# A change to a kernel

A Trainium2 kernel in Tile for eight cores. Each change is traced through the code before it is run; then its result is given, and at the end why.

## The inputs

From the reference program:

~~~python
kernel_name = 'mk_sandwich_d1_jaxref_r8_426251'
~~~

The reference program's inputs, by name, type and shape, before any split over the cores:

~~~text
L0_attn_x: bfloat16 [32, 256, 128]
L0_attn_Wq: bfloat16 [128, 128]
L0_attn_bq: bfloat16 [128]
L0_attn_Wk: bfloat16 [128, 128]
L0_attn_bk: bfloat16 [128]
L0_attn_Wv: bfloat16 [128, 128]
L0_attn_bv: bfloat16 [128]
L0_attn_Wo: bfloat16 [128, 128]
L0_attn_bo: bfloat16 [128]
L0_attn_gamma: bfloat16 [128]
L0_attn_beta: bfloat16 [128]
L0_ffn_gate_w: bfloat16 [8, 128]
L0_ffn_w_gate: bfloat16 [8, 512, 128]
L0_ffn_w_up: bfloat16 [8, 512, 128]
L0_ffn_w_down: bfloat16 [8, 128, 512]
~~~

## The kernel

This version passes the check below.

~~~python
import numpy as np
from concourse import mybir
AF = mybir.ActivationFunctionType
ALU = mybir.AluOpType
f32 = mybir.dt.float32
bf = mybir.dt.bfloat16
X = mybir.AxisListType.X
P = 128
NB = 4
S = 256
D = 128
H = 16
E = 8
EPS = 1e-5
ALL8 = ("core_a", "core_b", "hbm")
RG = [list(range(8))]
def input_shard_spec():
    return {
        "L0_attn_x": (ALL8, None, None),
        "L0_ffn_w_gate": (ALL8, None, None),
        "L0_ffn_w_up": (ALL8, None, None),
        "L0_ffn_w_down": (ALL8, None, None),
    }
def _constants():
    pos = np.arange(S, dtype=np.float32)[:, None]
    div = np.exp(np.arange(0, D, 2, dtype=np.float32) * (-np.log(10000.0) / D)).astype(np.float32)
    pe = np.zeros((S, D), np.float32)
    pe[:, 0::2] = np.sin(pos * div)
    pe[:, 1::2] = np.cos(pos * div)
    pe = pe.reshape(P, 2, D)
    peT = pe.transpose(2, 1, 0).reshape(P, S)
    ident = np.eye(P, dtype=np.float32)
    q = np.arange(P)
    msk = (((q[:, None] % 32) // 8) == np.arange(4)[None, :]).astype(np.float32)
    sgn = np.where(q < 32, 1.0, -1.0).astype(np.float32)[:, None]
    ini = np.where(q < 32, 0.0, 65.0).astype(np.float32)[:, None]
    first = np.concatenate([ident, peT, msk, sgn, ini], axis=1).astype(np.float32)
    iota = np.broadcast_to(np.arange(1, 65, dtype=np.float32)[:, None], (64, E)).reshape(1, 512)
    iota = np.broadcast_to(iota, (P, 512))
    second = np.concatenate([pe.reshape(P, S), iota], axis=1).astype(np.float32)
    return np.ascontiguousarray(first), np.ascontiguousarray(second)
def kernel(tc, ins, outs):
    nc = tc.nc
    V, A, G, T = nc.vector, nc.scalar, nc.gpsimd, nc.tensor
    x_d = ins["L0_attn_x"]
    out_d = outs[0]
    c1, c2 = _constants()
    c1_d = nc.inline_tensor(c1, name="consts1")
    c2_d = nc.inline_tensor(c2, name="consts2")
    from contextlib import ExitStack
    with ExitStack() as es:
        cp = es.enter_context(tc.sbuf_pool(name="cp", bufs=1))
        wp = es.enter_context(tc.sbuf_pool(name="wp", bufs=2))
        psc = es.enter_context(tc.psum_pool(name="psc", bufs=2))
        pbk = es.enter_context(tc.psum_pool(name="pbk", bufs=1))
        halves = []
        for i in range(4):
            bank = pbk.tile([P, 512], f32, name=f"bank{i}")
            halves += [bank[:, 0:256], bank[:, 256:512]]
        turn = {}
        def mmt(ring, dtype=f32):
            i = turn.get(ring, 0)
            turn[ring] = i + 1
            h = halves[ring[i % len(ring)]]
            return h if dtype == f32 else h.bitcast(dtype)
        R_PV = (0, 1)
        R_PU = (2, 3)
        R_PRE = (4, 5)
        R_CH = (4, 5)
        R_RT = (6, 7)
        R_GT = (0, 1, 2, 3)
        R_PY = (6, 7, 4, 5)
        xs = [cp.tile([P, 2, D], bf, name=f"x{b}") for b in range(NB)]
        cst = cp.tile([P, 390], f32, name="cst")
        cst2 = cp.tile([P, 768], f32, name="cst2")
        wqkvo = cp.tile([P, 4, D], bf, name="wqkvo")
        bcg = cp.tile([P, 3, D], bf, name="bcg")
        bcol = cp.tile([P, 4], bf, name="bcol")
        gw = cp.tile([E, D], bf, name="gw")
        wex = cp.tile([P, 3, 512], bf, name="wex")
        def ldx(eng, b):
            eng.dma_start(out=xs[b][:].rearrange("p j d -> p (j d)"),
                          in_=x_d[b, :, :].rearrange("(p j) d -> p (j d)", j=2))
        def ldw(eng, i):
            eng.dma_start(out=wqkvo[:, i, :], in_=ins["L0_attn_" + ("Wq", "Wk", "Wv", "Wo")[i]][:, :])
        def ldb(eng, i):
            with nc.allow_non_contiguous_dma(reason="bias column"):
                eng.dma_start(out=bcol[:, i:i + 1], in_=ins["L0_attn_" + ("bq", "bk", "bv")[i]][:].unsqueeze(1))
        ldx(nc.sync, 0)
        nc.scalar.dma_start(out=cst[:], in_=c1_d[:, :])
        ldw(nc.sync, 0)
        ldw(nc.scalar, 1)
        ldb(nc.sync, 0)
        ldb(nc.scalar, 1)
        ldw(nc.sync, 2)
        ldx(nc.sync, 1)
        ldx(nc.sync, 2)
        ldx(nc.sync, 3)
        ldb(nc.sync, 2)
        ldw(nc.sync, 3)
        nc.sync.dma_start(out=cst2[:], in_=c2_d[:, :])
        for i, n in enumerate(("gamma", "beta", "bo")):
            nc.sync.dma_start(out=bcg[:, i, :], in_=ins["L0_attn_" + n][:].partition_broadcast(P))
        nc.sync.dma_start(out=wex[:, 0, :], in_=ins["L0_ffn_w_gate"][0].rearrange("(p i) d -> p (i d)", i=4))
        nc.sync.dma_start(out=wex[:, 1, :], in_=ins["L0_ffn_w_up"][0].rearrange("(p i) d -> p (i d)", i=4))
        nc.sync.dma_start(out=wex[:, 2, :], in_=ins["L0_ffn_w_down"][0])
        nc.sync.dma_start(out=gw[:], in_=ins["L0_ffn_gate_w"][:, :])
        idf = cst[:, 0:128]
        peT = cst[:, 128:384]
        kmsk = cst[:, 384:388]
        sgn = cst[:, 388:389]
        ini = cst[:, 389:390]
        pe = cst2[:, 0:256].rearrange("p (j d) -> p j d", j=2)
        epst = cp.tile([P, 1], f32, name="epst")
        V.memset(epst[:], EPS)
        mhalf = cp.tile([P, 8], f32, name="mhalf")
        G.memset(mhalf[:], -0.5)
        ones = cp.tile([64, P], f32, name="ones")
        G.memset(ones[:], 1.0)
        bcol32 = cp.tile([P, 2], f32, name="bcol32")
        wo32 = cp.tile([P, D], f32, name="wo32")
        gb = cp.tile([P, 2, D], f32, name="gb")
        idb = cp.tile([P, P], bf, name="idb")
        iota = cp.tile([P, 64, E], bf, name="iota")
        pe2 = cp.tile([P, 2, D], f32, name="pe2")
        bvb = cp.tile([P, P], bf, name="bvb")
        bo2 = cp.tile([P, D], f32, name="bo2")
        gwT = cp.tile([P, E], f32, name="gwT")
        def consts_a():
            G.tensor_copy(bcol32[:, 0:1], bcol[:, 0:1])
            G.tensor_copy(bcol32[:, 1:2], bcol[:, 1:2])
        def consts_b():
            yield 0
            G.tensor_copy(idb[:], idf)
            G.tensor_copy(bvb[:], bcol[:, 2:3].to_broadcast([P, P]))
            pbo = mmt(R_PRE)
            T.matmul(pbo[:, 0:D], bvb[:], wqkvo[:, 3, :], start=True, stop=True)
            V.tensor_tensor(bo2[:], pbo[:, 0:D], bcg[:, 2, :], op=ALU.add)
            G.tensor_tensor(pe2[:], pe, bo2[:].unsqueeze(1).to_broadcast([P, 2, D]), op=ALU.add)
        def consts_c():
            yield 0
            G.tensor_copy(wo32[:], wqkvo[:, 3, :])
            G.tensor_copy(gb[:], bcg[:, 0:2, :])
            G.tensor_copy(iota[:].rearrange("p j e -> p (j e)"), cst2[:, 256:768])
            pgw = mmt(R_PRE, bf)
            T.transpose(pgw[:, 0:E], gw[:], idb[0:E, 0:E])
            V.tensor_copy(gwT[:], pgw[:, 0:E])
        def rstd_of(mv, n, name, act):
            r = wp.tile([P, n], f32, name=name)
            if act:
                A.activation(r[:], mv[:, :, 1], AF.Ln, bias=epst[:])
                A.activation(r[:], r[:], AF.Exp, scale=-0.5)
            else:
                G.tensor_scalar(r[:], mv[:, :, 1], EPS, None, op0=ALU.add)
                G.tensor_tensor(r[:], r[:], mhalf[:, 0:n], op=ALU.pow)
            return r
        def stats(src, name, act=False):
            n = len(src)
            st = wp.tile([P, n, 6], f32, name=name + "st")
            mv = wp.tile([P, n, 2], f32, name=name + "mv")
            for i, s in enumerate(src):
                V.bn_stats(st[:, i, :], s)
            for i, s in enumerate(src):
                V.bn_aggr(mv[:, i, :], st[:, i, :])
            return mv, rstd_of(mv, n, name + "r", act)
        def neg_mr(mv, r, n, name):
            nm = wp.tile([P, n], f32, name=name)
            V.scalar_tensor_tensor(nm[:], mv[:, :, 0], -1.0, r[:], op0=ALU.mult, op1=ALU.mult)
            return nm
        hres, pvs = [None] * NB, [None] * NB
        vaug = [None] * NB
        for b in range(NB):
            vaug[b] = cp.tile([P, 2, H, 32], bf, name=f"va{b}")
            V.memset(vaug[b][:], 0.0)
            V.memset(vaug[b][:, :, :, 8:9], 1.0)
        qT = [cp.tile([P, S], bf, name=f"q{b}") for b in range(NB)]
        kT = [cp.tile([P, 4, S], bf, name=f"k{b}") for b in range(NB)]
        xn = [cp.tile([P, 2, D], f32, name=f"xn{b}") for b in range(NB)]
        def ln1():
            mv, r = stats([xs[0][:, j, :] for j in range(2)], "l1a", act=False)
            nm = neg_mr(mv, r, 2, "l1an")
            A.activation(xn[0][:, 0, :], xs[0][:, 0, :], AF.Identity, scale=r[:, 0:1], bias=nm[:, 0:1])
            V.tensor_scalar(xn[0][:, 1, :], xs[0][:, 1, :], mv[:, 1, 0:1], r[:, 1:2], op0=ALU.subtract, op1=ALU.mult)
        def ln1b():
            mv, r = stats([xs[b][:, j, :] for b in range(1, NB) for j in range(2)], "l1b")
            nm = neg_mr(mv, r, 6, "l1bn")
            for b in range(1, NB):
                for j in range(2):
                    i = (b - 1) * 2 + j
                    G.tensor_scalar(xn[b][:, j, :], xs[b][:, j, :], r[:, i:i + 1], nm[:, i:i + 1], op0=ALU.mult, op1=ALU.add)
        def resid(b):
            hr = cp.tile([P, 2, D], f32, name=f"hr{b}")
            G.tensor_tensor(hr[:], xn[b][:], pe2[:], op=ALU.add)
            hres[b] = hr
        def pre(b):
            R_PRE = (4, 5, 6, 7) if b == 0 else (4, 5)
            ph = mmt(R_PRE)
            for j in range(2):
                T.transpose(ph[:, j * P:(j + 1) * P], xn[b][:, j, :], idf)
            hT = wp.tile([P, S], bf, name="hT")
            V.tensor_tensor(hT[:], ph[:, 0:S], peT, op=ALU.add)
            yield 1
            pk = mmt(R_PRE)
            T.matmul(pk[:, 0:S], wqkvo[:, 1, :], hT[:], start=True, stop=True)
            pq = mmt(R_PRE)
            T.matmul(pq[:, 0:S], wqkvo[:, 0, :], hT[:], start=True, stop=True)
            if b == 0:
                A.activation(qT[b][:], pq[:, 0:S], AF.Identity, bias=bcol32[:, 0:1])
                for g in range(4):
                    V.tensor_scalar(kT[b][:, g, :], pk[:, 0:S], bcol32[:, 1:2], kmsk[:, g:g + 1], op0=ALU.add, op1=ALU.mult)
            else:
                kc = wp.tile([P, S], bf, name="kc")
                V.tensor_scalar(kc[:], pk[:, 0:S], bcol32[:, 1:2], None, op0=ALU.add)
                V.tensor_scalar(qT[b][:], pq[:, 0:S], bcol32[:, 0:1], None, op0=ALU.add)
                for g in range(4):
                    V.tensor_scalar(kT[b][:, g, :], kc[:], kmsk[:, g:g + 1], None, op0=ALU.mult)
            yield 1
            pv = mmt(R_PRE)
            for j in range(2):
                T.matmul(pv[:, j * D:(j + 1) * D], hT[:, j * P:(j + 1) * P], wqkvo[:, 2, :], start=True, stop=True)
            V.tensor_copy(vaug[b][:, :, :, 0:8], pv[:, 0:S].rearrange("p (j h e) -> p j h e", j=2, h=H))
        scale = float(1.0 / np.sqrt(8.0))
        def run(gen):
            for _ in gen:
                pass
        def scores(i):
            b, g, rp = i // 8, i // 2 % 4, i % 2
            sc = psc.tile([P, 2, 2, S], f32, name="sc", tag="sc")
            for t in range(2):
                for hh in range(2):
                    r = 32 * (2 * rp + hh)
                    T.matmul(sc[:, hh, t, :], kT[b][r:r + 32, g, t * P:(t + 1) * P],
                             qT[b][r:r + 32, :], start=True, stop=True)
            pt = ptp.tile([P, 2, 2, S], bf, name="pt")
            A.activation(pt[:].rearrange("p a t s -> p (a t s)"), sc[:].rearrange("p a t s -> p (a t s)"),
                         AF.Exp, scale=scale)
            return pt
        pvs = {}
        def values(i, pt):
            b, g, rp = i // 8, i // 2 % 4, i % 2
            if rp == 0:
                pvs[i // 2] = mmt(R_PV)
            pv = pvs[i // 2]
            for t in range(2):
                for hh in range(2):
                    r = 2 * rp + hh
                    T.matmul(pv[32 * r:32 * r + 32, :], vaug[b][:, t, 4 * r + g, :], pt[:, hh, t, :],
                             start=(t == 0), stop=(t == 1), skip_group_check=True)
            if rp == 1:
                oU = wp.tile([P, S], f32, name="oU")
                V.tensor_copy(oU[:], pv[:])
                pvs[i // 2] = oU
        def normalise(k):
            b, g = k // 4, k % 4
            oU = pvs[k]
            pu = mmt(R_PU)
            for j in range(2):
                T.transpose(pu[:, j * P:(j + 1) * P], oU[:, j * P:(j + 1) * P], idf)
            puv = pu[:].rearrange("p (j r c) -> p j r c", j=2, r=4)
            rin = wp.tile([P, 2, 4], f32, name="rin")
            V.reciprocal(rin[:], puv[:, :, :, 8])
            V.tensor_tensor(os_[b][:, :, :, g, :], puv[:, :, :, 0:8], rin[:].unsqueeze(3).to_broadcast([P, 2, 4, 8]), op=ALU.mult)
        os_ = [cp.tile([P, 2, 4, 4, 8], f32, name=f"o{b}") for b in range(NB)]
        ptp = es.enter_context(tc.sbuf_pool(name="ptp", bufs=4))
        r2m, zbs, x1 = [None] * NB, [None] * NB, [None] * NB
        logs = [None] * NB
        def chain(b, lg, bi, act=False):
            po = mmt(R_CH)
            for j in range(2):
                T.transpose(po[:, j * P:(j + 1) * P], os_[b][:, j].rearrange("p r g e -> p (r g e)"), idf)
            oT = wp.tile([P, S], f32, name="oT")
            (A.copy if act else V.tensor_copy)(oT[:], po[:, 0:S])
            yield 1
            py = mmt(R_CH)
            for j in range(2):
                T.matmul(py[:, j * D:(j + 1) * D], oT[:, j * P:(j + 1) * P], wo32[:], start=True, stop=True)
            y = wp.tile([P, 2, D], f32, name="y")
            V.tensor_tensor(y[:].rearrange("p j d -> p (j d)"), py[:, 0:S], hres[b][:].rearrange("p j d -> p (j d)"), op=ALU.add)
            mv, r = stats([y[:, j, :] for j in range(2)], "l2", act)
            w = wp.tile([P, 2, D], f32, name="w")
            for j in range(2):
                V.scalar_tensor_tensor(w[:, j, :], y[:, j, :], mv[:, j, 0:1], gb[:, 0, :], op0=ALU.subtract, op1=ALU.mult)
                V.scalar_tensor_tensor(w[:, j, :], w[:, j, :], r[:, j:j + 1], gb[:, 1, :], op0=ALU.mult, op1=ALU.add)
            mv2, r2 = stats([w[:, j, :] for j in range(2)], "l3", act)
            c = cp.tile([P, 2], f32, name=f"c{b}")
            V.tensor_tensor(c[:], mv2[:, :, 0], r2[:], op=ALU.mult)
            r2m[b] = c
            xx = cp.tile([P, 2, D], f32, name=f"x1{b}")
            for j in range(2):
                V.scalar_tensor_tensor(xx[:, j, :], w[:, j, :], r2[:, j:j + 1], xs[b][:, j, :], op0=ALU.mult, op1=ALU.add)
            x1[b] = xx
            mv3, r3 = stats([xx[:, j, :] for j in range(2)], "l4", act)
            z = wp.tile([P, 2, D], f32, name="z")
            for j in range(2):
                V.tensor_scalar(z[:, j, :], xx[:, j, :], mv3[:, j, 0:1], r3[:, j:j + 1], op0=ALU.subtract, op1=ALU.mult)
            zb = cp.tile([P, 2, D], bf, name=f"zb{b}")
            G.tensor_copy(zb[:], z[:])
            zbs[b] = zb
            yield 8
            pz = mmt(R_CH)
            for j in range(2):
                T.transpose(pz[:, j * P:(j + 1) * P], z[:, j, :], idf)
            zT = wp.tile([P, S], f32, name="zT")
            (A.copy if act else V.tensor_copy)(zT[:], pz[:, 0:S])
            yield 1
            pl = mmt(R_CH)
            for j in range(2):
                T.matmul(pl[:, j * E:(j + 1) * E], zT[:, j * P:(j + 1) * P], gwT[:], start=True, stop=True)
            V.tensor_copy(lg[:, :, bi, :], pl[:, 0:2 * E].rearrange("p (j e) -> p j e", j=2))
        affs = [cp.tile([P, 2, 4, E], f32, name=f"aff{i}") for i in range(2)]
        for t in affs:
            G.memset(t[:], 0.0)
        wall = cp.tile([P, 8, 1536], bf, name="wall")
        def weights():
            wT = cp.tile([P, 1536], bf, name="wT")
            for m in range(3):
                pw = mmt(R_RT, bf)
                for i in range(4):
                    src = wex[:, m, i * 128:(i + 1) * 128] if m < 2 else wex[:, m, :].rearrange("p (q i) -> p i q", i=4)[:, i, :]
                    T.transpose(pw[:, i * P:(i + 1) * P], src, idb[:])
                yield 2
                V.tensor_copy(wT[:, m * 512:(m + 1) * 512], pw[:, 0:512])
            with tc.collective(replica_groups=RG, shared_outs=[wall[:]], sems=1) as cc:
                inc = cc.remote_dma_broadcast_einops(wall[:], wT[:], remote_sem=cc.sems[0], repeat="R p f -> S p R f")
                cc.wait_inc(cc.sems[0], inc, acquire=[wall[:]])
        res = {}
        def router(bs, lg, gi):
            n = len(bs)
            m = wp.tile([P, 2, n], f32, name="rm")
            V.tensor_reduce(m[:], lg[:], axis=X, op=ALU.max)
            e = wp.tile([P, 2, n, E], f32, name="re")
            V.tensor_tensor(e[:], lg[:], m[:].unsqueeze(3).to_broadcast([P, 2, n, E]), op=ALU.subtract)
            A.activation(e[:], e[:], AF.Exp)
            V.tensor_reduce(m[:], e[:], axis=X, op=ALU.add)
            V.reciprocal(m[:], m[:])
            aff = affs[gi]
            V.tensor_tensor(aff[:, :, 0:n, :], e[:], m[:].unsqueeze(3).to_broadcast([P, 2, n, E]), op=ALU.mult)
            affb = wp.tile([P, 2, n, E], bf, name="affb")
            G.tensor_copy(affb[:], aff[:, :, 0:n, :])
            yield 2
            pa = mmt(R_RT)
            T.transpose(pa[0:64, 0:P], aff[:].rearrange("p j b e -> p (j b e)"), idf)
            aT = wp.tile([64, P], f32, name="aT")
            V.tensor_copy(aT[:], pa[0:64, 0:P])
            wk = wp.tile([64, P], f32, name="wk")
            m8 = wp.tile([64, 65], f32, name="m8")
            V.memset(m8[:, 0:1], 3.0e38)
            cur = aT
            for it in range(8):
                V.max(m8[:, 1 + 8 * it:9 + 8 * it], cur[:])
                if it < 7:
                    V.match_replace(wk[:], m8[:, 1 + 8 * it:9 + 8 * it], cur[:], -1e30)
                    cur = wk
            mb = wp.tile([32, 65], f32, name="mb")
            V.tensor_copy(mb[:], m8[32:64, ::-1])
            V.tensor_tensor(mb[:], m8[0:32, :], mb[:], op=ALU.min)
            thr = wp.tile([64, 1], f32, name="thr")
            V.tensor_reduce(thr[0:32, :], mb[:], axis=X, op=ALU.max)
            V.tensor_copy(thr[32:64, :], thr[0:32, :])
            msk = wp.tile([64, P], f32, name="msk")
            V.tensor_scalar(msk[:], aT[:], thr[:], sgn[0:64], op0=ALU.is_ge, op1=ALU.mult)
            cum = wp.tile([64, P], f32, name="cum")
            V.tensor_tensor_scan(cum[:], ones[:], msk[:], ini[0:64], op0=ALU.mult, op1=ALU.add)
            posT = wp.tile([64, P], f32, name="posT")
            V.scalar_tensor_tensor(posT[:], aT[:], thr[:], cum[:], op0=ALU.is_ge, op1=ALU.mult)
            yield 9
            pp = mmt(R_RT)
            T.transpose(pp[:, 0:64], posT[:], idf[0:64, 0:64])
            pos = wp.tile([P, 2, 4, E], bf, name="pos")
            V.tensor_copy(pos[:].rearrange("p j b e -> p (j b e)"), pp[:, 0:64])
            xin = cp.tile([P, E, n, 64], bf, name=f"xin{gi}")
            GT = cp.tile([P, 2, E, P], bf, name=f"GT{gi}")
            ohs = {}
            for bi, b in enumerate(bs):
                for j in range(2):
                    oh = ohp.tile([P, 64, E], bf, name="oh")
                    V.tensor_tensor(oh[:], iota[:], pos[:, j, bi, :].unsqueeze(1).to_broadcast([P, 64, E]), op=ALU.is_equal)
                    ohs[b, j] = oh
                for hf in range(2):
                    px = mmt(R_RT)
                    for j in range(2):
                        T.matmul(px[:], zbs[b][:, j, :], ohs[b, j][:, 32 * hf:32 * hf + 32, :].rearrange("p j e -> p (j e)"),
                                 start=(j == 0), stop=(j == 1))
                    (A.copy if hf else V.tensor_copy)(xin[:, :, bi, 32 * hf:32 * hf + 32], px[:].rearrange("p (k e) -> p e k", e=E))
            gs = cp.tile([P, E], f32, name=f"gs{gi}")
            def late():
                pg = mmt(R_GT)
                for bi, b in enumerate(bs):
                    for ee in range(E):
                        for j in range(2):
                            T.matmul(pg[64 * bi:64 * bi + 64, ee:ee + 1], ohs[b, j][:, :, ee], affb[:, j, bi, ee:ee + 1],
                                     start=(j == 0), stop=(j == 1))
                V.tensor_copy(gs[:], pg[:, 0:E])
                for j in range(2):
                    for hf in range(2):
                        pT = mmt(R_GT, bf)
                        for bi, b in enumerate(bs):
                            for e4 in range(4):
                                T.transpose(pT[64 * bi:64 * bi + 64, e4 * P:(e4 + 1) * P], ohs[b, j][:, :, 4 * hf + e4], idb[:])
                        A.copy(GT[:, j, 4 * hf:4 * hf + 4].rearrange("p e s -> p (e s)"), pT[:])
            res[gi] = (xin, GT, gs, late)
        ohp = es.enter_context(tc.sbuf_pool(name="ohp", bufs=8))
        def ffn(bs, xin, GT, gs, late, gi):
            n = len(bs)
            W = n * 64
            ysb = cp.tile([P, E, D], bf, name=f"ysb{gi}")
            py = None
            for ee in range(E):
                if ee == 1:
                    late()
                gu = psc.tile([P, 2, 4, W], f32, name="gu", tag="sc")
                for m in range(2):
                    for i in range(4):
                        T.matmul(gu[:, m, i, :], wall[:, ee, m * 512 + i * 128:m * 512 + (i + 1) * 128],
                                 xin[:, ee].rearrange("p b k -> p (b k)"), start=True, stop=True)
                sg = wp.tile([P, 4, W], bf, name="sg")
                A.activation(sg[:], gu[:, 0], AF.Silu)
                hh = wp.tile([P, 4, W], bf, name="hh")
                V.tensor_tensor(hh[:], sg[:], gu[:, 1], op=ALU.mult)
                if ee % 2 == 0:
                    py = mmt(R_PY)
                for i in range(4):
                    T.matmul(py[0:W, (ee % 2) * D:(ee % 2 + 1) * D], hh[:, i, :], wall[:, ee, 1024 + i * 128:1024 + (i + 1) * 128],
                             start=(i == 0), stop=(i == 3))
                if ee % 2 == 1:
                    V.tensor_tensor(ysb[:, ee - 1:ee + 1, :], py[:].rearrange("p (e d) -> p e d", e=2),
                                    gs[:, ee - 1:ee + 1].unsqueeze(2).to_broadcast([P, 2, D]), op=ALU.mult)
            for bi, b in enumerate(bs):
                pf = mmt(R_PY)
                for j in range(2):
                    for ee in range(E):
                        T.matmul(pf[:, j * D:(j + 1) * D], GT[64 * bi:64 * bi + 64, j, ee, :],
                                 ysb[64 * bi:64 * bi + 64, ee, :], start=(ee == 0), stop=(ee == E - 1))
                mv, r = stats([pf[:, j * D:(j + 1) * D] for j in range(2)], "l5")
                nm = wp.tile([P, 2], f32, name="l5n")
                V.scalar_tensor_tensor(nm[:], mv[:, :, 0], -1.0, r[:], op0=ALU.mult, op1=ALU.mult)
                V.tensor_tensor(nm[:], nm[:], r2m[b][:], op=ALU.subtract)
                vv = wp.tile([P, 2, D], f32, name="vv")
                ob = wp.tile([P, 2, D], bf, name="ob")
                for j in range(2):
                    A.activation(vv[:, j, :], pf[:, j * D:(j + 1) * D], AF.Identity, scale=r[:, j:j + 1], bias=nm[:, j:j + 1])
                V.tensor_tensor(ob[:], vv[:], x1[b][:], op=ALU.add)
                send(b, ob)
        def send(b, ob):
            ev = cp.tile([P, 8, 2 * D], bf, name=f"ev{b}")
            with tc.collective(replica_groups=RG, shared_outs=[ev[:]], sems=1) as cc:
                inc = cc.remote_dma_broadcast_einops(ev[:], ob[:].rearrange("p j d -> p (j d)"), remote_sem=cc.sems[0], repeat="R p f -> S p R f")
                cc.wait_inc(cc.sems[0], inc, acquire=[ev[:]])
            nc.sync.dma_start(out=out_d.rearrange("(r b) (p j) d -> b p r (j d)", b=NB, j=2)[b], in_=ev[:])
        lgA = cp.tile([P, 2, 2, E], f32, name="lgA")
        lgB = cp.tile([P, 2, 2, E], f32, name="lgB")
        dum = wp.tile([P, 1], f32, name="dum")
        A.activation(dum[:], epst[:], AF.Exp)
        consts_a()
        ln1()
        def seq(*gens):
            for g in gens:
                yield from g
        def wait_for(n, g):
            yield n
            yield from g
        tracks = []
        def track(start, *gens):
            tracks.append([start, seq(*gens)])
        def tick(step):
            for tr in tracks:
                if tr[1] is not None and tr[0] <= step:
                    try:
                        tr[0] = step + max(1, next(tr[1]))
                    except StopIteration:
                        tr[1] = None
        def resid_g(b):
            resid(b)
            yield 1
        def finish():
            for tr in tracks:
                if tr[1] is not None:
                    run(tr[1])
        track(2, pre(1))
        track(5, consts_b(), resid_g(0), resid_g(1), resid_g(2), resid_g(3), consts_c())
        track(8, pre(2))
        track(13, pre(3))
        track(10, chain(0, lgA, 0))
        track(12, weights())
        track(18, chain(1, lgA, 1))
        track(29, router([0, 1], lgA, 0))
        track(26, chain(2, lgB, 0))
        ENG = mybir.EngineType
        with tc.manual_schedule(engines={ENG.PE, ENG.Activation}):
            run(pre(0))
            ln1b()
            pts = {0: scores(0)}
            for i in range(33):
                if i + 1 < 32:
                    pts[i + 1] = scores(i + 1)
                if i >= 1:
                    values(i - 1, pts.pop(i - 1))
                if i >= 3 and i % 2 == 1:
                    normalise((i - 3) // 2)
                tick(i)
            normalise(15)
        finish()
        run(chain(3, lgB, 1))
        run(router([2, 3], lgB, 1))
        ffn([0, 1], *res[0], 0)
        ffn([2, 3], *res[1], 1)
~~~

## The check

Each version is built for the chip and then run in the instruction-level simulator with its race detector on. The run must end, and the outputs must be finite and agree with the reference within bounds. A version can fail by a data race, a semaphore race, a deadlock, NaN or inf, wrong values, a read of memory that it has not written, or a refusal by the build. The simulator fills memory that was never written with NaN and refuses most reads of bytes that still belong to an earlier tile. Tile gives a tile its slot at its first write; tiles of one tag take their slots in the order in which the code first writes them, while other ready work may be reordered; a deadlock over slots is found when the kernel is built. The race detector takes semaphore waits and drains, with what follows from them, as order. Queue order serves between TensorE's matmuls and transposes, except in the row-tile case below; on another engine it does not order a compute instruction's write after an earlier compute instruction's read, whatever the distance. It also counts as data races, when nothing orders them, two engines on one PSUM bank and 32-partition quadrant, reads included; two matmuls from different row tiles of one tiling mode into one bank and quadrant; and two Pool instructions in which different Q7 cores both read or both write the same 16 partitions, the cores being counted from each operand's start partition. A wait on an engine's compute instruction covers its earlier compute instructions. Most reads of SBUF or PSUM bytes last written under another tensor's name are refused, padding included.

## Change 1, to the kernel above

~~~diff
--- before.py
+++ after.py
@@ -53,9 +53,10 @@
         wp = es.enter_context(tc.sbuf_pool(name="wp", bufs=2))
         psc = es.enter_context(tc.psum_pool(name="psc", bufs=2))
         pbk = es.enter_context(tc.psum_pool(name="pbk", bufs=1))
-        halves = []
+        halves, halves_full = [], []
         for i in range(4):
             bank = pbk.tile([P, 512], f32, name=f"bank{i}")
+            halves_full.append(bank[:])
             halves += [bank[:, 0:256], bank[:, 256:512]]
         turn = {}
         def mmt(ring, dtype=f32):
@@ -66,7 +67,7 @@
         R_PV = (0, 1)
         R_PU = (2, 3)
         R_PRE = (4, 5)
-        R_CH = (4, 5)
+        R_CH = (6, 7)
         R_RT = (6, 7)
         R_GT = (0, 1, 2, 3)
         R_PY = (6, 7, 4, 5)
@@ -199,7 +200,7 @@
                 T.transpose(ph[:, j * P:(j + 1) * P], xn[b][:, j, :], idf)
             hT = wp.tile([P, S], bf, name="hT")
             V.tensor_tensor(hT[:], ph[:, 0:S], peT, op=ALU.add)
-            yield 1
+            yield 2
             pk = mmt(R_PRE)
             T.matmul(pk[:, 0:S], wqkvo[:, 1, :], hT[:], start=True, stop=True)
             pq = mmt(R_PRE)
@@ -214,7 +215,7 @@
                 V.tensor_scalar(qT[b][:], pq[:, 0:S], bcol32[:, 0:1], None, op0=ALU.add)
                 for g in range(4):
                     V.tensor_scalar(kT[b][:, g, :], kc[:], kmsk[:, g:g + 1], None, op0=ALU.mult)
-            yield 1
+            yield 2
             pv = mmt(R_PRE)
             for j in range(2):
                 T.matmul(pv[:, j * D:(j + 1) * D], hT[:, j * P:(j + 1) * P], wqkvo[:, 2, :], start=True, stop=True)
@@ -270,7 +271,7 @@
                 T.transpose(po[:, j * P:(j + 1) * P], os_[b][:, j].rearrange("p r g e -> p (r g e)"), idf)
             oT = wp.tile([P, S], f32, name="oT")
             (A.copy if act else V.tensor_copy)(oT[:], po[:, 0:S])
-            yield 1
+            yield 2
             py = mmt(R_CH)
             for j in range(2):
                 T.matmul(py[:, j * D:(j + 1) * D], oT[:, j * P:(j + 1) * P], wo32[:], start=True, stop=True)
@@ -302,7 +303,7 @@
                 T.transpose(pz[:, j * P:(j + 1) * P], z[:, j, :], idf)
             zT = wp.tile([P, S], f32, name="zT")
             (A.copy if act else V.tensor_copy)(zT[:], pz[:, 0:S])
-            yield 1
+            yield 2
             pl = mmt(R_CH)
             for j in range(2):
                 T.matmul(pl[:, j * E:(j + 1) * E], zT[:, j * P:(j + 1) * P], gwT[:], start=True, stop=True)
@@ -314,7 +315,7 @@
         def weights():
             wT = cp.tile([P, 1536], bf, name="wT")
             for m in range(3):
-                pw = mmt(R_RT, bf)
+                pw = mmt(R_PRE, bf)
                 for i in range(4):
                     src = wex[:, m, i * 128:(i + 1) * 128] if m < 2 else wex[:, m, :].rearrange("p (q i) -> p i q", i=4)[:, i, :]
                     T.transpose(pw[:, i * P:(i + 1) * P], src, idb[:])
@@ -449,6 +450,8 @@
             nc.sync.dma_start(out=out_d.rearrange("(r b) (p j) d -> b p r (j d)", b=NB, j=2)[b], in_=ev[:])
         lgA = cp.tile([P, 2, 2, E], f32, name="lgA")
         lgB = cp.tile([P, 2, 2, E], f32, name="lgB")
+        warm = cp.tile([P, 512], bf, name="warm")
+        G.memset(warm[:], 0.25)
         dum = wp.tile([P, 1], f32, name="dum")
         A.activation(dum[:], epst[:], AF.Exp)
         consts_a()
@@ -476,17 +479,20 @@
             for tr in tracks:
                 if tr[1] is not None:
                     run(tr[1])
-        track(2, pre(1))
-        track(5, consts_b(), resid_g(0), resid_g(1), resid_g(2), resid_g(3), consts_c())
+        track(1, pre(1))
+        track(6, consts_b(), resid_g(0), resid_g(1), resid_g(2), resid_g(3), consts_c())
         track(8, pre(2))
-        track(13, pre(3))
+        track(15, pre(3))
         track(10, chain(0, lgA, 0))
-        track(12, weights())
+        track(20, weights())
         track(18, chain(1, lgA, 1))
-        track(29, router([0, 1], lgA, 0))
+        track(31, router([0, 1], lgA, 0))
         track(26, chain(2, lgB, 0))
+        pbk_w = [halves_full[0], halves_full[1]]
         ENG = mybir.EngineType
         with tc.manual_schedule(engines={ENG.PE, ENG.Activation}):
+            for i in range(13):
+                T.matmul(pbk_w[i % 2], warm[:, 0:P], warm[:], start=True, stop=True)
             run(pre(0))
             ln1b()
             pts = {0: scores(0)}
~~~

### Trace

1. Hunks in order.
 - `halves_full` collects the whole-bank views of bank0..bank3, four [128,512] f32 tiles.
 - `R_CH` moves from (4,5) to (6,7), so from bank2 to bank3. It now equals `R_RT`, and `turn` is keyed by the tuple.
 - `pre` yields 2 twice instead of 1, touching wp tags `hT` and `kc`.
 - `chain` yields 2 at its short waits, touching tags `oT` and `zT`.
 - `weights` takes `pw` from `R_PRE`, bank2 halves 4,5, instead of bank3.
 - `warm`, [128,512] bf16, is a new cp tile set by `G.memset`.
 - Track starts: pre(1) 2→1, consts 5→6, pre(3) 13→15, weights 12→20, router 29→31.
 - Thirteen matmuls go into bank0 and bank1 before `run(pre(0))`.

2. Track times by hand, with `tr[0] = step + max(1, next(...))`.
 - pre(1) runs at 1, 3, 5. pre(2) runs at 8, 10, 12. pre(3) runs at 15, 17, 19.
 - Consts: 6 yields 0; 7 runs the body of `consts_b` and resid(0); 8, 9, 10 run resid(1..3); 11 enters `consts_c`, which yields 0; 12 runs its body.
 - chain(0): 10, 12, 20, 22. chain(1): 18, 20, 28, 30. chain(2): 26, 28, then 36, which falls to `finish()`.
 - weights: 20, 22, 24, 26. router: 31, then 33, which falls to `finish()`, since the loop ends at i=32.

3. Are q, k and v traced before their uses? `scores(8)` is issued at i=7, and kT[1] is written at 3. `values(8)` comes at i=9, and vaug[1] is filled at 5. `scores(16)` comes at i=15 with kT[2] at 10; `values(16)` at i=17 with vaug[2] at 12. `scores(24)` comes at i=23 with kT[3] at 17; `values(24)` at i=25 with vaug[3] at 19. All writes precede their reads in code order, so Tile's tracking sees them as producers.

4. Does chain(0) reach `wo32` before it exists? Its second piece runs at step 12: `T.matmul(py..., wo32[:]...)`. `G.tensor_copy(wo32[:], wqkvo[:, 3, :])` also runs at step 12. `tick` goes through `tracks` in list order; consts is entry 1 and chain(0) is entry 4, so the copy is traced first in that same tick. `gb` and `gwT` come from the same body. `hres[0]` was set at 7. The margin is zero steps but the order is right. `pe2`, which resid(0) reads, is written at 7 just before.

5. Does each chain find its attention output? normalise(k) runs at i=2k+3. For b=0, k=3 is i=9 and chain(0) starts at 10. For b=1, k=7 is i=17 and the start is 18. For b=2, k=11 is i=25 and the start is 26. chain(3) runs after `normalise(15)`.

6. Does the router read a complete `lgA`? chain(0) writes column 0 at 22 and chain(1) writes column 1 at 30. The router opens at 31 with `V.tensor_reduce(m[:], lg[:], ...)`. With the old start of 29 it would have come before the second write; 31 clears it. In `finish()` the router runs to its end and then chain(2), which writes `lgB`; chain(3) and the second router follow. `zbs[0]` and `zbs[1]` were made at 12 and 20, before px.

7. A ring half held over a yield could be handed out again. Only `weights` holds one: transposes into `pw`, `yield 2`, then `V.tensor_copy(wT[...], pw[:, 0:512])`. Its spans are 20–22, 22–24 and 24–26. Other users of key (4,5) are pre(1..3), `pbo` and `pgw`, the last at 19. No other draw falls in these spans. In bf16 the half is 512 wide, which is exactly the copy.

8. The shared counter of `R_CH` and `R_RT`: `po`, `py`, `pz`, `pl`, `pa`, `pp` and `px` are each filled and emptied within one piece. At step 20, chain(0) draws for pz and chain(1) then for po's successor py; both evacuations are traced before the next reuse. Sharing the counter only alternates 6 and 7.

9. Could a `first_mm` in bank3 clear another group's bits? The only accumulating group drawn there by these rings is `px`, with j=0 then j=1 consecutive in code. The chain's matmuls use `start=True, stop=True` and could harm only by landing between the two. Inside the manual block the PE order is the code order, and px is traced only after it. There Tile keeps queue order between TensorE accesses to one bank, so chain(2) and chain(3) transposes stay behind the px pairs traced earlier. The bank cleared is the whole 2 KiB, as the Trainium skill's page "PSUM — Partial Sum Buffer" says, so this ordering is what matters; it holds.

10. Two engines on bank3: DVE and ACT read one half while PE writes the other. All four banks are single tiles, and Tile serializes a same-bank pair of two engines within a tensor. The same closes bank2, where `pw` is copied by DVE.

11. Row tiles in bank3: chain operands all have K=128. `pp` has K=64 at rows 0–63, and its DVE copy is traced before the next bank3 write. The `pf` pair uses rows 0–63, then 64–127, in halves 6 and 7. `R_PY` has its own key, so the draws are py 6,7,4,5 and pf 6,7. The DVE and ACT reads of the first pf stand between, in the same bank, so the second waits on them and through them on the first.

12. Warm matmuls: out `bank[:]` is 512 f32, one bank; lhsT is `warm[:, 0:P]` at 128×128 bf16; rhs is 128×512 bf16. That is within the limits for one matmul. `G.memset(warm[:], 0.25)` writes every byte first. i=0,2,..,12 hit bank0 and the odd ones bank1. No instruction reads the result before `values` and `normalise` overwrite their halves.
 - Written bits left by them: `values` begins each quadrant with `start=(t == 0)`, which clears that quadrant, and t=1 then adds to fresh data. `pu` transposes use a fresh write.
 - PE after PE in one bank is served by queue order, and neither uses a split row tile there.

13. Slots with two buffers. hT: the third first write, pre(2) at 8, needs pre(0)'s readers, which are traced before the loop; the fourth, at 15, needs pre(1)'s, which end at 5. z: chain(0) 12–20, chain(1) 20–28, chain(2) from 28; at most two live, and at 20 chain(0)'s read is traced before chain(1)'s write. oT spans are 10–12, 18–20, 26–28; zT 20–22 and 28–30. No old reader stands behind a new writer on the in-order PE or ACT, so no slot cycle is found.

14. The collective moves to step 26; `wT` is written whole by then, at 22, 24 and 26. `wall` is first read in `ffn`, after `wait_inc(..., acquire=[wall[:]])`. SBUF grows by 1 KiB per partition.

15. Weighing. No fault was found. The riskiest new access is the chain's sharing of bank3 with the router's `px` pairs after the manual block, closed by px being traced contiguously and by queue order per bank. Next comes `wo32` at step 12, closed by the list order in `tick`. The forecast is a pass.

Verdict before the run: it passes the check (chance of passing: 91 in 100).

### Result

The version passed the check.

## Why change 1 passed

A near version read memory that it had not written, or went out of bounds:

~~~text
concourse.bass_interp.WorkerFailure: Worker process crashed during simulation: 1 (exit code 1), 2 (exit code 1), 3 (exit code 1), 4 (exit code 1), 5 (exit code 1), 6 (exit code 1), 7 (exit code 1), 8 (exit code 1)
Worker 1 raised RuntimeError: Attempt to read data for sbuf tensor lgA_195 (id: 52) accessed memory that's partially uninitialized
(The other workers' errors are in this exception's `raised`, and on stderr.)
~~~

From that version to this one:

~~~diff
--- before.py
+++ after.py
@@ -487,5 +487,5 @@
         track(20, weights())
         track(18, chain(1, lgA, 1))
-        track(29, router([0, 1], lgA, 0))
+        track(31, router([0, 1], lgA, 0))
         track(26, chain(2, lgB, 0))
         pbk_w = [halves_full[0], halves_full[1]]
~~~

The change could most easily have broken at the router's start. The code decides this: `lgA` gets its second column only in the last piece of `chain(1, lgA, 1)`, and `router` opens with `V.tensor_reduce(m[:], lg[:], axis=X, op=ALU.max)` over the whole tile. A read traced before its write has no producer to wait for.

With the new `yield 2` lines, chain(1) runs its pieces at steps 18, 20, 28 and 30, so `V.tensor_copy(lg[:, :, bi, :], ...)` with `bi` 1 is traced at 30. The line `track(31, router([0, 1], lgA, 0))` puts the reduction one step later.

The near version differs only in `track(29, ...)`. There the reduction is traced at 29, when chain(0) has filled column 0 at 22 and column 1 is still empty. The message fits exactly: `lgA_195` is "partially uninitialized", so half of it was written.

In the kernel before the change 29 was safe. With `yield 1` chain(1) ran at 18, 19, 27 and 28, so the column was complete one step earlier.

On a chip. No chip run of this version is shown, and a pass in the simulator leaves that open.

The trace in hindsight. The forecast was right. Step 6 decided it: it set the second column's write at 30, the router at 31, and said that a start of 29 "would have come before the second write", which the near version's run shows. One step is false in part: the draws in step 11 hold for the first `ffn` call only. `turn` keeps its count, so the second call draws py 4,5,6,7 and pf 4,5, which puts that pf pair in bank2. The same DVE and ACT reads stand between the pair there, so the verdict does not change. The step counts of chains, consts, weights and router, the ring spans of `weights`, and the wp slot spans recount as stated. The pass settles, for the simulator, the doubts over the warm matmuls' written bits, the bank shared by `R_CH` and `R_RT`, and `wo32` at step 12. No step rested on a left-out line.

To carry over. When yields inside step-scheduled generators are lengthened, recompute the step of each generator's last write and compare it with the start of every track that reads that tile whole.
